# A change to a kernel

A Trainium2 kernel in raw Bass. Each change is traced through the code before it is run; then its result is given, and at the end why.

## The inputs

From the reference program:

~~~python
kernel_name = 'mk_early_fusion_embed_d1_tok_img256_r4_73974f'
~~~

The reference program's inputs, by name, type and shape:

~~~text
x: float32 [64, 64, 64, 3]
x_txt: int32 [64, 77]
L0_tok_fc0_w: float32 [3, 32]
L0_tok_fc0_b: float32 [32]
L0_tok_ln0_g: float32 [32]
L0_tok_ln0_b: float32 [32]
L0_tok_w1r: float32 [4, 32, 32, 12, 12]
L0_tok_w1i: float32 [4, 32, 32, 12, 12]
L0_tok_w2r: float32 [4, 32, 32, 12, 12]
L0_tok_w2i: float32 [4, 32, 32, 12, 12]
L0_tok_conv_w: float32 [4, 32, 32]
L0_tok_conv_b: float32 [4, 32]
L0_tok_ln_g: float32 [4, 32]
L0_tok_ln_b: float32 [4, 32]
L0_tok_fc1_w: float32 [32, 128]
L0_tok_fc1_b: float32 [128]
L0_tok_fc2_w: float32 [128, 64]
L0_tok_fc2_b: float32 [64]
L0_tok_fc3_w: float32 [64, 1]
L0_tok_fc3_b: float32 [1]
L0_txt_token_emb: float32 [8000, 64]
L0_txt_instr_emb: float32 [1024, 64]
L0_txt_arg_emb: float32 [1024, 64]
L0_txt_gamma: float32 [64]
L0_txt_beta: float32 [64]
L0_attn_W_qkv: float32 [192, 64]
L0_attn_W_proj: float32 [64, 64]
L0_attn_b_proj: float32 [64]
L0_attn_temperature: float32 [1]
L0_ffn_route_id: int32 [64]
L0_ffn_Wi: float32 [128, 64]
L0_ffn_bi: float32 [128]
L0_ffn_Wr: float32 [2, 16, 128, 128]
L0_ffn_br: float32 [2, 16, 128]
L0_ffn_Ws: float32 [2, 1, 128, 128]
L0_ffn_bs: float32 [2, 1, 128]
L0_ffn_Wo: float32 [64, 128]
L0_ffn_bo: float32 [64]
~~~

## The kernel

This version passes the check below. Parts that the changes do not touch are left out, as marked.

~~~python
import numpy as np
import concourse.bass as bass
from concourse import mybir
from contextlib import ExitStack
F32 = mybir.dt.float32
I32 = mybir.dt.int32
ALU = mybir.AluOpType
ACT = mybir.ActivationFunctionType
AX = mybir.AxisListType
IMGS, Y, X, C = 64, 64, 64, 32
PAIRS = IMGS // 2
KX, KYH = 12, 12
KY = 2 * KYH
MODES = KYH * KX
LAYERS = 4
CH = C // 2
STEM = 0
COUPLES = PAIRS // 2
TRIG = 2 * KX
# ... lines 20 to 25 left out
ROWBUFS = 4
# ... lines 27 to 30 left out
def waits_apart(eng, passed):
    eng.sem_inc(passed, 1)
# ... lines 33 to 49 left out
def token_network(nc, t, tokens):
    with ExitStack() as ctx:
        def sb(name, shape, dt=F32):
            return ctx.enter_context(nc.sbuf_tensor(name, shape, dt))
        def sem(name):
            return ctx.enter_context(nc.semaphore(name))
        h_dram = nc.dram_tensor("h_scratch", [PAIRS, 128, 16 * 128], F32).ap()
        g_dram = nc.dram_tensor("g_scratch", [IMGS, KY, 2, 2, 6 * CH * 2], F32).ap()
        wsb = sb("wsb", [128, MODES, 2, C])
        xsb = sb("xsb", [128, MODES, IMGS])
        hc = [sb(f"hc{p}", [128, 16, 128]) for p in range(2)]
# ... lines 61 to 67 stand in the diff
        zt = [sb(f"zt{h}", [128, 2, 512]) for h in range(2)]
        var = [sb(f"var{u}", [128, 16]) for u in range(2)]
        rstd = [sb(f"rstd{u}", [128, 16]) for u in range(2)]
        mhalf = sb("mhalf", [128, 16])
        sums, root, inv, step = ([sb(f"{n}{h}", [128, 2, 16]) for h in range(2)] for n in ("sums", "root", "inv", "step"))
        wmean = sb("wmean", [128, WCH, 2])
        gs = [sb(f"gs{n}", [2 * IMGS, 2, KX // 2, 2, CH]) for n in range(ROWBUFS)]
        xin = [sb(f"xin{p}", [128, 2, 128]) for p in range(2)]
        a1 = sb("a1", [128, 4, 512])
        a2 = [sb(f"a2{k}", [128, 2, 512]) for k in range(2)]
        hst = [wsb[:, 16 * p:16 * p + 16].rearrange("p m s c -> p (m s c)") for p in range(2)]
        ident = sb("ident", [128, 128])
        d1 = sb("d1", [128, 2, 2 * KX, 2])
        cy = sb("cy", [128, KY])
        gbx = sb("gbx", [128, LAYERS, 2, C])
        dyi = sb("dyi", [128, 2, 32])
        ex = sb("ex", [128, 128])
        sgn = sb("sgn", [128, 1])
        cw = sb("cw", [128, LAYERS, 2 * C])
        cwm = sb("cwm", [128, LAYERS, 2])
        cwl = sb("cwl", [128, 2 * C])
        cb = sb("cb", [64, LAYERS, C])
        cbm = sb("cbm", [64, LAYERS])
        f0 = sb("f0", [128, C, 16])
# ... lines 92 to 94 left out
        fc1 = sb("fc1", [128, 128])
        fc1b = sb("fc1b", [128, 1])
# ... lines 97 to 115 left out
        ps = ctx.enter_context(nc.psum_tensor("ps", [128, 8, 512], F32))
# ... lines 117 to 129 left out
        passed = sem("passed")
        zeroed = sem("zeroed")
# ... lines 132 to 155 left out
        z_psr = sem("z_psr")
        zb_ready = [sem(f"zb_ready{c}") for c in range(2)]
        zl_psr = sem("zl_psr")
# ... lines 159 to 161 left out
        gt_in = [sem(f"gt_in{p}") for p in range(2)]
# ... lines 163 to 165 left out
        g_out = [sem(f"g_out{n}") for n in range(ROWBUFS)]
        gt_ready = sem("gt_ready")
# ... lines 168 to 178 left out
        tnorm = sem("tnorm")
        trstd_ready = sem("trstd_ready")
        txt_out = sem("txt_out")
        block = ctx.enter_context(nc.Block())
        loads = [(f0, t["fc0"]), (cb, t["conv_b"]), (cw, t["conv_w"]), (gbx, t["gbx"]), (lnp, t["lnp"]), (stem_gb, t["stem_gb"]),
                 (ident, t["ident"]), (d1, t["d1"]), (cy, t["cy"])]
        late_loads = [(dyi, t["dyi"]), (ex, t["ex"]), (sgn, t["sgn"]), (fc1, t["fc1_w"]), (fc1b, t["fc1_b"]),
                      (fc2, t["fc2_w"]), (fc2b, t["fc2_b"]), (fc3, t["fc3_w"]), (fc3b, t["fc3_b"])]
        CONSTS = 16
        TNORM = 16
        NCONST = 16 * len(loads)
        NLATE = 16 * len(late_loads)
        def rank(s, g):
            return s * PAIRS + g
# ... lines 193 to 195 left out
        def stored(eng, s, r):
            if r >= ROWBUFS:
                eng.wait_ge(g_out[r % ROWBUFS], 32 * (KY // ROWBUFS * (s - 1) + r // ROWBUFS))
        def z_part(tile, c, n):
            return tile[0:64 + 2 * TRIG].rearrange("k e (c n) -> k c e n", n=16)[:, c:c + n]
        def z_part_last(tile, c, n):
            return tile[0:64 + 2 * TRIG].rearrange("k e (v c r) -> k c (e v) r", v=2, r=8)[:, c:c + n]
# ... lines 203 to 205 left out
        def _(sp):
            for dst, src in loads:
                sp.dma_start(dst[:], src[:]).then_inc(const_in, 16)
            sp.wait_ge(xin_ones, 2)
            def load_x(i, p):
                for u in range(2):
                    sp.dma_start(xin[p][64 * u:64 * u + 48], t["x"][bass.ds(2 * i + p, 1), u]
                                 .rearrange("a k j n -> (a k) j n")).then_inc(xin_in[p], 16)
            for p in range(2):
                load_x(0, p)
            for dst, src in late_loads:
# ... lines 217 to 223 stand in the diff
                    waits_apart(sp, passed)
                sp.dma_start(wsb[:, bass.ds(i * WCH, WCH)], t["w"][bass.ds(s, 1), :, bass.ds(i * WCH, WCH)]
                             .rearrange("a p m s c -> (a p) m s c")).then_inc(w_in, 16)
            def h_half(g, h):
                return h_dram[bass.ds(g, 1), :, 1024 * h:1024 * h + 1024].rearrange("a p n -> (a p) n")
            def store_h(s, g, h):
                sp.wait_ge(hc_ready, 4 * rank(s, g) + 2 * h + 2)
                waits_apart(sp, passed)
                sp.dma_start(h_half(g, h), ho[h][:].rearrange("p a n -> p (a n)")).then_inc(h_out[h], 16)
            def load_h(b, g, h):
                sp.dma_start(hc[b][:, 8 * h:8 * h + 8, :].rearrange("p a n -> p (a n)"), h_half(g, h)
# ... lines 235 to 241 stand in the diff
                g = 2 * i + p
                if behind(i, p, h, 0, 2):
                    if p == 0 and h == 0:
                        load_w(0, i)
                    if h == 1 and (nxt := behind(i, p, 0, -4, 2)):
                        sp.wait_ge(main_ready, 2 * rank(0, g) + 2)
                        waits_apart(sp, passed)
# ... lines 249 to 252 left out
            def between(s, final):
                for h in range(2):
                    sp.wait_ge(h_out[h], 16 * PAIRS * s)
                waits_apart(sp, passed)
                for b in range(2 if final else 1):
                    for h in range(2):
                        load_h(b, b, h)
                for r in range(KY):
                    row = (s - 1) * KY + r
                    sp.wait_ge(gs_ready, row + 1)
                    waits_apart(sp, passed)
                    for b in range(2):
                        sp.dma_start(g_dram[:, r, :, b, :],
                                     gs[r % ROWBUFS][64 * b:64 * b + IMGS].rearrange("i g x s c -> i g (x s c)")
                                     ).then_inc(g_out[r % ROWBUFS], 16)
                for n in range(ROWBUFS):
# ... lines 269 to 280 stand in the diff
                    g = 2 * i + p
                    if p == 0 and h == 0 and behind(i, p, h, 0, 2):
                        load_w(s, i)
                    if nxt := where(i, p, h, -2):
                        sp.wait_ge(main_ready, 2 * rank(s, g) + h + 1)
# ... lines 286 to 292 stand in the diff
                        for lag in (3, 2):
                            if c := where(i, p, h, lag):
                                store_h(s, *c)
                each_step(sp, step, 2, 2)
            def last_pass(s):
                between(s, True)
                def step(i, p, h):
# ... lines 300 to 306 stand in the diff
                        waits_apart(sp, passed)
                        load_h(p, *nxt)
                    if h == 0 and (c := behind(i, p, 1, 4, 2)):
                        n = 2 * c[0] + c[1]
                        sp.wait_ge(hst_ready, 2 * n + 2)
                        waits_apart(sp, passed)
                        for m in range(2):
                            for k in range(2):
                                for u in range(2):
                                    row = 32 * (2 * k + u)
                                    sp.dma_start(
                                        tokens[bass.ds(2 * n + m, 1)].rearrange("a y x -> (a y) x")[0:Y]
# ... lines 319 to 326 left out
            with sp.Fori(1, LAYERS) as s:
                layer_pass(s)
            last_pass(LAYERS)
# ... lines 330 to 333 left out
        def _(pe):
# ... lines 335 to 346 left out
            def widen(s, b, g, h):
                q = 2 * rank(s, g) + h
                pe.wait_ge(norm_ready, 2 * q if is_last(s) else 2 * q - 2)
                if h == 0:
                    if is_last(s):
                        pe.wait_ge(zl_ready, 8 * g + 8)
                    else:
                        for c in range(2):
                            pe.wait_ge(zb_ready[c], rank(s, g) - PAIRS + 1)
                for u in range(2):
                    k = slice(64 * u, 64 * u + 2 * TRIG)
                    nc.tensor.matmul(main_ps(s, h, u), ex[k], zb[b][k, h, :],
                                     start=True, stop=False, skip_group_check=True, tile_position=(64 * u, 0))
            def conv(s, b, g, h):
                if is_last(s):
                    pe.wait_ge(h_in[b][h], 16 * ((LAYERS - 1) * PAIRS * (1 - b) + (g - b) // 2 + 1) if isinstance(g, int)
                               else loaded_last(b, g))
                else:
                    pe.wait_ge(h_in[b][h], 16 * (rank(s, g) - PAIRS + 1))
                if isinstance(g, int) and g == 0 and h == 0:
                    pe.wait_ge(cw_ready, s)
                waits_apart(pe, passed)
                for r in range(8):
                    for u in range(2):
                        for m in range(2):
                            k = slice(64 * u, 64 * u + 64)
# ... lines 373 to 377 left out
            def modes(z, b, k, col):
                for c in range(2):
# ... lines 380 to 386 stand in the diff
                if first == 0:
                    pe.wait_ge(gt_ready, rank(s, g) - PAIRS + 1)
                    pe.wait_ge(x_ready, PAIRS * s if isinstance(g, int) and g < 3 else rank(s, g) - 2)
                    waits_apart(pe, passed)
                for k in range(first, end):
                    last = modes(z_mid, 0, k, k)
                if end == 16:
                    last.then_inc(z_psr, 1)
            def i1_last(b, g, h, e):
                if h == 0 and e == 0:
                    pe.wait_ge(gt_ready, rank(LAYERS, g) - PAIRS + 1)
                if isinstance(g, int):
                    at_least(pe, zl_ready, 8 * g + 4 * h + 2 * e)
                waits_apart(pe, passed)
                for k in range(4):
                    last = modes(z_last, b, 8 * h + 4 * e + k, k)
                last.then_inc(zl_psr, 1)
            def turn(s, b, g, h, k):
                n = 4 * rank(s, g) + 2 * h
# ... lines 406 to 410 left out
                for a in range(4):
                    src = hp[b][:, :, :, :, 8 * h + 4 * k + a].rearrange("p u c v -> p (u c v)")
                    last = nc.tensor.transpose(t_mid[:, 128 * a:128 * a + 128], src, ident[:])
                last.then_inc(t_ready, 1)
            def turn_last(g, h, k):
# ... lines 416 to 418 left out
                for a in range(4):
                    src = zt[h][:].rearrange("p u (n r) -> p (u n) r", r=8)[:, :, 2 * a + k]
                    last = nc.tensor.transpose(t_last[:, 128 * a:128 * a + 128], src, ident[:])
                last.then_inc(t_ready, 1)
            def f1(s, b, g, j):
                if j == 0 and s is STEM:
                    pe.wait_ge(norm_ready, 4 * g + 4)
                elif j == 0:
                    pe.wait_ge(hp_ready, 4 * rank(s, g) + 4)
# ... lines 428 to 437 left out
            def f2(s, b, g, m):
                if m == 0:
                    pe.wait_ge(a_ready, 4 * rank(s, g) + 4)
# ... lines 441 to 499 left out
            def mix(s):
                pe.wait_ge(x_ready, PAIRS * s)
                pe.wait_ge(w_cent, COUPLES * s)
                waits_apart(pe, passed)
                for r in range(KY):
                    row = (s - 1) * KY + r
                    if r >= ROWBUFS:
                        pe.wait_ge(gs_ready, row - ROWBUFS + 1)
                        waits_apart(pe, passed)
# ... lines 509 to 516 left out
                pe.wait_ge(gs_ready, KY * s)
            def fc1_rows(g, h, k):
                n = 4 * g + 2 * h + k
                pe.wait_ge(hc_ready, 4 * PAIRS * LAYERS + n + 1)
                at_least(pe, a2_ready, n)
                pe.wait_ge(zl_ready, batches_before(g, h, k))
                for y in range(4):
                    rows = slice(32 * y, 32 * y + 32)
# ... lines 525 to 583 left out
        def _(act):
            act.wait_ge(const_in, NCONST)
            act.wait_ge(consts_ready, CONSTS)
            def square(s, g, h, u):
# ... lines 588 to 590 left out
                if is_last(s):
                    dst = sql[u][:, :, 0:C, :].rearrange("p v c r -> p v (c r)")
                else:
                    dst = sq[u][:, 0:C, :].rearrange("p (v c) n -> p v (c n)", v=2)
                nc.scalar.activation(dst, main_ps(s, h, u).rearrange("p (v n) -> p v n", v=2), ACT.Square
                                     ).then_inc(sq_ready, 1)
            def gelu(s, g, h, u):
                if u == 0 and h == 0:
                    act.wait_ge(a_psr, 4 * rank(s, g))
                if u == 0 and h == 1:
                    act.wait_ge(t_ready, 4 * rank(s, g))
                act.wait_ge(zt_ready, 4 * (rank(s, g) - PAIRS) + 2 * h + u + 1)
                nc.scalar.activation(hp_unit(0, h, u), zt[h][:, u].rearrange("p (n r) -> p n r", r=8), ACT.Gelu
                                     ).then_inc(hp_ready, 1)
            def hc_copy(s, g, h, k):
                if k == 0:
                    at_least(act, h_out[h], 16 * rank(s, g))
                act.wait_ge(t_ready, 4 * rank(s, g) + 2 * h + k + 1)
                dst = ho[h][:, 4 * k:4 * k + 4].rearrange("p a n -> p (a n)")
                if s is STEM:
                    nc.scalar.activation(dst, t_mid, ACT.Identity, bias=stem_gb[:, 1:2], scale=stem_gb[:, 0:1]).then_inc(hc_ready, 1)
                else:
                    nc.scalar.copy(dst, t_mid).then_inc(hc_ready, 1)
# ... lines 614 to 616 left out
            def affine(g, h, k):
                act.wait_ge(t_ready, 4 * rank(LAYERS, g) + 2 * h + k + 1)
                nc.scalar.activation(ho[h][:, 4 * k:4 * k + 4].rearrange("p a n -> p (a n)"), t_last, ACT.Identity,
                                     bias=lnp[:, 1:2], scale=lnp[:, 0:1]).then_inc(hc_ready, 1)
            def a_copy(s, b, g, j):
                act.wait_ge(a_psr, 4 * rank(s, g) + j + 1)
                nc.scalar.copy(asb[b][:, :, 8 * j:8 * j + 8, :].rearrange("p x g s -> p g x s"),
                               a_ps.rearrange("p (g x s) -> p g x s", g=8, s=2)).then_inc(a_ready, 1)
            def z_copy(s, g):
                act.wait_ge(z_psr, rank(s, g) - PAIRS + 1)
                nc.scalar.copy(z_part(zb[0], CH, CH), z_mid[1][0:64 + 2 * TRIG].rearrange("k (c e n) -> k c e n", c=CH, e=2)
                               ).then_inc(zb_ready[1], 1)
            def x_copy(s, g):
                act.wait_ge(x_psr, rank(s, g) + 1)
                dst, src = xsb[:, :, bass.ds(2 * g, 2)], x_ps.rearrange("p (m k) -> p k m", m=2)
                if s is STEM:
# ... lines 633 to 645 stand in the diff
                    g, t, old = 2 * i + p, where(i, p, h, 2), behind(i, p, h, 3, 2)
                    if behind(i, p, h, 0, 2):
                        square(STEM, g, h, 0)
                        square(STEM, g, h, 1)
# ... lines 650 to 662 left out
            def layer(s):
                def even(i, p):
# ... lines 665 to 671 left out
                    if here:
                        square(s, here[0], 0, 1)
                    if old:
# ... lines 675 to 688 stand in the diff
                        square(s, here[0], 1, 0)
                        square(s, here[0], 1, 1)
                    if old:
# ... lines 692 to 701 left out
            def conv_weights(s):
                act.wait_ge(main_ready, 2 * PAIRS * s)
                nc.scalar.copy(cwl[:], cw[:, bass.ds(s - 1, 1)].rearrange("p a n -> p (a n)")).then_inc(cw_ready, 1)
            def gelu1(g, h, k):
                act.wait_ge(f1_psr, 4 * g + 2 * h + k + 1)
                for u in range(2):
                    nc.scalar.activation(a1[:, 2 * u:2 * u + 2, :], f1_ps[:, 2 * u:2 * u + 2, :], ACT.Gelu, bias=fc1b[:]
# ... lines 709 to 727 left out
            stem()
            act.sem_inc(hp_ready, 4 * PAIRS)
            act.wait_ge(late_in, NLATE)
# ... lines 731 to 737 stand in the diff
            for h in range(2):
                act.wait_ge(h_out[h], 16 * PAIRS * LAYERS)
            last_pass(LAYERS)
        @block.vector
        def _(dve):
            def text_rows():
# ... lines 744 to 754 left out
                link(v.tensor_tensor(top[0][:, PAD:], add[0][:, PAD:], pos, ALU.mult))
# ... lines 756 to 761 left out
                for half in range(2):
                    k, r, w = TH * half, slice(64 * half, 64 * half + 64), TH if half == 0 else TXT - TH
                    for m, src in enumerate((state[r, k:k + w], add[b][r, PAD + k:PAD + k + w], args[r, k:k + w])):
                        v.tensor_copy(idx[r, m, 0:w], src).then_inc(idx_ready, 1)
# ... lines 766 to 782 left out
            def text_end(n):
                v, wide = nc.vector, [128, TH, 64]
                if n == 0:
                    dve.wait_ge(trstd_ready, 1)
                    v.tensor_tensor(emb[:], emb[:], tstat[:].unsqueeze(2).to_broadcast(wide), ALU.mult).then_inc(tnorm, 1)
                if n == 1:
                    dve.wait_ge(tnorm, TNORM - 2)
                    v.tensor_tensor(emb[:], emb[:], txt_gb[:, 0:1, :].to_broadcast(wide), ALU.mult).then_inc(tnorm, 1)
# ... lines 791 to 800 left out
            for n, (tile, mean, shape) in enumerate(small):
                nc.vector.tensor_reduce(mean, tile, axis=AX.X, op=ALU.add).then_inc(small_step, 1)
                dve.wait_ge(small_step, 2 * n + 1)
                nc.vector.tensor_scalar(mean, mean, 1.0 / C, None, ALU.mult).then_inc(small_step, 1)
# ... lines 805 to 811 left out
            nc.vector.tensor_scalar(stem_gb[:, 3:4], stem_gb[:, 3:4], float(Y * X), None, ALU.mult).then_inc(consts_ready, 1)
            for gain in (gbx[:, :, 0, :], lnp[:, 0:1], stem_gb[:, 0:1], stem_gb[:, 2:3]):
                nc.vector.tensor_scalar(gain, gain, float(np.sqrt(C)), None, ALU.mult).then_inc(consts_ready, 1)
            nc.vector.memset(ps[:, 5:7, :], 0.0).then_inc(consts_ready, 1)
            dve.wait_ge(consts_ready, CONSTS - 1)
            nc.vector.tensor_scalar(cb[:], cb[:], float(Y * X), None, ALU.mult).then_inc(consts_ready, 1)
            dve.wait_ge(consts_ready, CONSTS)
            def reduce(s, g, h, u):
                n = 4 * rank(s, g) + 2 * h + u
                dve.wait_ge(sq_ready, n + 1)
                if s is STEM:
                    at_least(dve, root_ready, 2 * g + h - 1)
                    dst, src = sums[h][:, u], sq[u][:].rearrange("p c n -> p n c")
                    nc.vector.tensor_reduce(dst, src, axis=AX.X, op=ALU.add).then_inc(var_ready, 1)
                    return
                at_least(dve, rstd_ready, n - 1)
                if is_last(s):
                    dst, src = var[u][:].rearrange("p (v r) -> p v r", v=2), sql[u][:].rearrange("p v c r -> p v r c")
                else:
                    dst, src = var[u][:], sq[u][:].rearrange("p c n -> p n c")
                nc.vector.tensor_reduce(dst, src, axis=AX.X, op=ALU.add).then_inc(var_ready, 1)
            def normalise(s, g, h, u):
                n = 4 * rank(s, g) + 2 * h + u
                dve.wait_ge(rstd_ready, n + 1)
                if is_last(s):
                    dve.wait_ge(t_ready, 2 * (2 * rank(s, g) + h) - 2)
                    by_px = lambda tile: tile.rearrange("p (v c r) -> p v c r", v=2, c=C)
                    scale = rstd[u][:].rearrange("p (v r) -> p v r", v=2).unsqueeze(2).to_broadcast([128, 2, C, 8])
                else:
                    at_least(dve, hp_ready, n - 3)
                    by_px = lambda tile: tile.rearrange("p (c n) -> p c n", c=C)
                    scale = rstd[u][:].unsqueeze(1).to_broadcast([128, C, 16])
                nc.vector.tensor_tensor(by_px(zt[h][:, u]), by_px(main_ps(s, h, u)), scale, ALU.mult).then_inc(norm_ready, 1)
            def stem_scale(g, h):
# ... lines 846 to 850 left out
                v.tensor_tensor(step[h][:], inv[h][:], inv[h][:], ALU.mult).then_inc(newton, 1)
                dve.wait_ge(newton, 4 * q + 2)
                v.scalar_tensor_tensor(step[h][:], step[h][:], -0.5, sums[h][:], ALU.mult, ALU.mult).then_inc(newton, 1)
                dve.wait_ge(newton, 4 * q + 3)
                v.scalar_tensor_tensor(inv[h][:], step[h][:], 1.5, inv[h][:], ALU.add, ALU.mult).then_inc(newton, 1)
            def stem_normalise(b, g, h, u):
# ... lines 857 to 860 left out
                nc.vector.tensor_tensor(hp[b][:, u, :, :, 8 * h:8 * h + 8],
                                        main_ps(STEM, h, u).rearrange("p (c v r) -> p c v r", v=2, r=8),
                                        inv[h][:, u].rearrange("p (v r) -> p v r", v=2).unsqueeze(1).to_broadcast([128, C, 2, 8]),
                                        ALU.mult).then_inc(norm_ready, 1)
            def channels(s, which):
                return gbx[:, bass.ds(s, 1), which, :].rearrange("p a c -> p (a c)")
            def gain(s, g, h, u):
                z = zt[h][:, u].rearrange("p (c n) -> p c n", c=C)
                dve.wait_ge(norm_ready, 4 * rank(s, g) + 2 * h + u + 1)
                nc.vector.tensor_tensor(z, z, channels(s, 0).unsqueeze(2).to_broadcast([128, C, 16]), ALU.mult
                                        ).then_inc(gain_ready, 1)
            def bias(s, g, h, u):
                z = zt[h][:, u].rearrange("p (c n) -> p c n", c=C)
                dve.wait_ge(gain_ready, 4 * rank(s, g) + 2 * h + u + 1)
                nc.vector.tensor_tensor(z, z, channels(s, 1).unsqueeze(2).to_broadcast([128, C, 16]), ALU.add
                                        ).then_inc(zt_ready, 1)
            def z_copy(s, g):
                dve.wait_ge(z_psr, rank(s, g) - PAIRS + 1)
                nc.vector.tensor_copy(z_part(zb[0], 0, CH), z_mid[0][0:64 + 2 * TRIG].rearrange("k (c e n) -> k c e n", c=CH, e=2)
                                      ).then_inc(zb_ready[0], 1)
            def z_copy_last(b, g, h, e):
                dve.wait_ge(zl_psr, 4 * g + 2 * h + e + 1)
                for c in range(2):
# ... lines 884 to 895 stand in the diff
                if not (isinstance(i, int) and i == 0 and s is STEM):
                    dve.wait_ge(w_cent, COUPLES * s + i)
                nc.vector.tensor_reduce(wmean[:], wsb[:, bass.ds(i * WCH, WCH)],
# ... lines 899 to 955 left out
            def last_pass(s):
                def step(i, p, h):
# ... lines 958 to 962 left out
                    if c:
                        normalise(s, *c, 1)
# ... lines 965 to 971 stand in the diff
                        z_copy_last(1 - p, *nxt, 1)
                    if behind(i, p, h, 0, 2):
# ... lines 974 to 983 left out
                nc.vector.tensor_scalar(hst[b][:, 512 * h:512 * h + 512], f3_ps, fc3b[:], None, ALU.add).then_inc(hst_ready, 1)
            def mix(s):
                for r in range(KY):
                    stored(dve, s, r)
                    dve.wait_ge(mix_ready, (s - 1) * KY + r + 1)
                    copy = nc.vector.tensor_copy(gs[r % ROWBUFS][:].rearrange("i g a s c -> i g (a s) c"),
                                                 ps[:, r % ROWBUFS, 0:KX * C].rearrange("i (n g c) -> i g n c", g=2, c=CH))
                    if r == 0:
                        copy.then_inc(gs_part, 1)
                        dve.wait_ge(gs_part, s)
                        dc = gs[0][0:IMGS, :, 0, 0, :]
                        copy = nc.vector.tensor_tensor(dc, dc, cb[:, bass.ds(s - 1, 1), :]
                                                       .rearrange("p a (g c) -> p (a g) c", g=2), ALU.add)
                    copy.then_inc(gs_ready, 1)
            stem()
            dve.wait_ge(x_ready, PAIRS)
            nc.vector.tensor_scalar(xsb[:, 0, :], xsb[:, 0, :], stem_gb[:, 3:4], None, ALU.add).then_inc(dc_ready, 1)
            dve.sem_inc(gain_ready, 4 * PAIRS)
            text_norm()
            dve.wait_ge(late_in, NLATE)
            with dve.Fori(1, LAYERS) as s:
                mix(s)
# ... lines 1006 to 1021 stand in the diff
                pool.wait_ge(var_ready, 4 * rank(s, g) + 2 * h + u + 1)
                nc.gpsimd.tensor_tensor(rstd[u][:], var[u][:], mhalf[:], ALU.pow).then_inc(rstd_ready, 1)
            def w_centre(s, i):
                k = COUPLES * s + i
                chunk = wsb[:, bass.ds(i * WCH, WCH)]
# ... lines 1027 to 1029 left out
                waits_apart(pool, passed)
                nc.gpsimd.tensor_scalar(wmean[:], wmean[:], 1.0 / C, None, ALU.mult).then_inc(w_sub, 1)
# ... lines 1032 to 1035 left out
                waits_apart(pool, passed)
                nc.gpsimd.tensor_tensor(chunk[:, :, 0, :], chunk[:, :, 0, :], sgn[:].unsqueeze(2).to_broadcast([128, WCH, C]),
                                        ALU.mult).then_inc(w_cent, 1)
            def run_pass(s, final=False):
                def step(i, p, h):
                    if behind(i, p, h, 0, 2):
                        for u in range(2):
                            rstds(s, 2 * i + p, h, u)
                        if p == 0 and h == 1 and not final:
# ... lines 1045 to 1055 left out
            def gather(first, count):
                for k, c in [divmod(n, TH) for n in range(first, first + count)]:
                    dst = emb[:, c, :] if k == 0 else [tile[:, c - at.start, :] for at, tile in (rows1, rows2)[k - 1]
                                                       if at.start <= c < at.stop][0]
                    nc.gpsimd.indirect_dma_start(
                        out=dst, out_offset=None, in_=t[("token_emb", "instr_emb", "arg_emb")[k]],
                        in_offset=bass.IndirectOffsetOnAxis(ap=idx[:, k, c:c + 1], axis=0)).then_inc(gathered, 16)
            stem()
            pool.sem_inc(rstd_ready, 4 * PAIRS)
# ... lines 1065 to 1074 left out
def attention_and_experts(nc, t, tokens, out):
    with ExitStack() as ctx:
        def sb(name, shape, dt=F32):
            return ctx.enter_context(nc.sbuf_tensor(name, shape, dt))
        def sem(name):
            return ctx.enter_context(nc.semaphore(name))
# ... lines 1081 to 1127 left out
        ps = ctx.enter_context(nc.psum_tensor("pst", [128, 8, 512], F32))
# ... lines 1129 to 1190 left out
        def _(sp):
            for dst, name in loads:
                sp.dma_start(dst[:], t[name]).then_inc(t_const, 16)
# ... lines 1194 to 1200 left out
            for dst, name in expert_loads:
                sp.dma_start(dst[:], t[name]).then_inc(t_experts, 16)
            sp.wait_ge(t_setup, 4)
            def step(i, p, b):
                if b == 0 and at(i, p, 0, 0):
                    if not (isinstance(i, int) and i == 0):
                        sp.wait_ge(h1_ready, num(i, p) - 1)
                        waits_apart(sp, t_passed)
                    load(xr[p], i, p, xr_in[p])
                if b == 0 and at(i, p, 0, 0) and (c := at(i, p, 0, -6)):
                    sp.wait_ge(xn_ready, num(i, p) + 1)
                    waits_apart(sp, t_passed)
                    load(xs[p], c[0], c[1], xs_in[p])
                if b == 2 and (c := at(i, p, 0, 6)):
                    sp.wait_ge(fin_ready, num(c[0], c[1]) + 1)
                    waits_apart(sp, t_passed)
# ... lines 1217 to 1223 left out
        def _(pe):
# ... lines 1225 to 1227 left out
            def front1(i, p):
# ... lines 1229 to 1231 left out
                waits_apart(pe, t_passed)
# ... lines 1233 to 1249 left out
            def scores(i, p, b):
# ... lines 1251 to 1255 left out
                waits_apart(pe, t_passed)
                for h in range(2):
                    for m in range(2):
                        rows = slice(64 * h, 64 * h + 64)
# ... lines 1260 to 1284 left out
            def back_o(i, p):
                g = num(i, p)
                pe.wait_ge(osb_ready, g + 1)
                pe.wait_ge(q_ready, min(g + 3, PAIRS) if isinstance(g, int) else g + 3)
                waits_apart(pe, t_passed)
# ... lines 1290 to 1360 left out
        def _(act):
# ... lines 1362 to 1391 left out
            def oT_copy(i, p):
                act.wait_ge(oT_psr, num(i, p) + 1)
                nc.scalar.copy(oT[0:64].rearrange("d b n -> d (b n)"), fr_ps[0][0:64, 0:384]).then_inc(oT_ready, 1)
            def yT_copy(i, p):
                act.wait_ge(yT_psr, num(i, p) + 1)
                nc.scalar.copy(yT[0:64].rearrange("d b n -> d (b n)"), ff_ps[0:64, 0:384]).then_inc(yT_ready, 1)
# ... lines 1398 to 1436 left out
        def _(dve):
# ... lines 1438 to 1449 left out
            nc.vector.tensor_scalar(hmask[:], hmask[:], temp[:], None, ALU.mult).then_inc(t_setup, 1)
            def norm(x, n, sq, st, mu, va, chain, base, va_ready, g, free):
# ... lines 1452 to 1454 left out
                nc.vector.tensor_scalar(mu[:], st[:], 1.0 / 64, None, ALU.mult).then_inc(chain, 1)
# ... lines 1456 to 1459 left out
                nc.vector.tensor_tensor(sq[:], n[:], n[:], ALU.mult).then_inc(chain, 1)
                dve.wait_ge(chain, base + 4 * g + 4)
                nc.vector.tensor_reduce(va[:], sq[:], axis=AX.X, op=ALU.add).then_inc(va_ready, 1)
            def norm_end(n, rs, rs_ready, n_ready, g):
                dve.wait_ge(rs_ready, 2 * g + 2)
                nc.vector.tensor_tensor(n[:], n[:], rs[:].unsqueeze(2).to_broadcast([128, 3, 64]), ALU.mult).then_inc(n_ready, 1)
# ... lines 1466 to 1484 left out
            def o_norm(i, p):
# ... lines 1486 to 1491 left out
                nc.vector.tensor_tensor(osb[:].rearrange("p b (h d) -> p (b h) d", h=HEADS),
                                        sums[:, :, 0:HD], rden[:].unsqueeze(2).to_broadcast([128, 3 * HEADS, HD]),
                                        ALU.mult).then_inc(osb_ready, 1)
# ... lines 1495 to 1512 left out
            def final(i, p):
# ... lines 1514 to 1547 left out
        def _(pool):
            pool.wait_ge(t_setup, 6)
            def power(va, rs, va_ready, rs_ready, i, p):
                g = num(i, p)
                pool.wait_ge(va_ready, g + 1)
                waits_apart(pool, t_passed)
                nc.gpsimd.tensor_scalar(va[:], va[:], 1.0 / 64, EPS, ALU.mult, ALU.add).then_inc(rs_ready, 1)
                pool.wait_ge(rs_ready, 2 * g + 1)
                nc.gpsimd.tensor_tensor(rs[:], va[:], mh[:], ALU.pow).then_inc(rs_ready, 1)
            def keys(i, p, m):
# ... lines 1558 to 1562 left out
                nc.gpsimd.tensor_tensor(km[p][:, m], kT[:, m:m + 1, :].to_broadcast(wide), hmask[:].unsqueeze(2).to_broadcast(wide),
                                        ALU.mult).then_inc(km_ready, 1)
# ... lines 1565 to 1594 left out
def layouts(inp):
# ... lines 1596 to 1625 left out
    out["fc1_w"] = np.tile(f("L0_tok_fc1_w"), (4, 1))
# ... lines 1627 to 1640 left out
    rows = lambda a: np.concatenate([a, np.zeros((128 - len(a),) + a.shape[1:])])
# ... lines 1642 to 1652 left out
    for n, k in enumerate(("wq", "wk", "wv")):
        out[k] = np.tile(rows(f("L0_attn_W_qkv")[64 * n:64 * n + 64].T), (1, 1 if k == "wv" else 2))
    out["wp"] = rows(np.concatenate([f("L0_attn_W_proj").T, f("L0_attn_b_proj")[None]]))
    out["wi"] = rows(f("L0_ffn_Wi").T)
# ... lines 1657 to 1662 left out
    kx, n64 = np.arange(KX), np.arange(64)
# ... lines 1664 to 1666 left out
    d1 = np.zeros((2, 64, 2, 2, KX, 2))
    ex = np.zeros((2, KX, 2, 2, 64))
    weight = np.where(kx == 0, 1.0, 2.0)[:, None] / (64 * 64)
    for m in range(2):
        d1[m, :, 0, m, :, 0], d1[m, :, 0, m, :, 1] = np.cos(tx), -np.sin(tx)
# ... lines 1672 to 1678 stand in the diff
    by_u = lambda a: np.concatenate([a.reshape(KY, 2, 8, 2, 2).transpose(0, 3, 1, 4, 2).reshape(KY, 2, 32), np.zeros((8, 2, 32))])
    out["dyi"] = np.tile(np.concatenate([by_u(np.cos(ty.T)), by_u(-np.sin(ty.T))]), (2, 1, 1))
    out["sgn"] = np.tile([1.0, -1.0], 2 * C)[:, None]
    out["ident"] = np.eye(128)
    return {k: np.ascontiguousarray(v, dtype=v.dtype if v.dtype.kind == "i" else np.float32) for k, v in out.items()}
def kernel(**inputs):
    import concourse.bacc as bacc
    from concourse.bass_utils import run_bass_kernel_spmd
    nc = bacc.Bacc("TRN2", target_bir_lowering=False, num_devices=1)
    arrays = {f"in_{k}": v for k, v in layouts(inputs).items()}
    t = {k[3:]: nc.dram_tensor(k, v.shape, mybir.dt.from_np(v.dtype), kind="ExternalInput").ap()
         for k, v in arrays.items()}
    out = nc.dram_tensor("out", [IMGS, TOK, 64], F32, kind="ExternalOutput").ap()
    tokens = nc.dram_tensor("tokens", [IMGS, TOK, 64], F32).ap()
# ... lines 1693 to 1696 left out
~~~

## The check

Each version is built for the chip and then run in the instruction-level simulator with its race detector on. The run must end, and the outputs must be finite and agree with the reference within bounds. A version can fail by a data race, a semaphore race, a deadlock, NaN or inf, wrong values, a read of memory that it has not written, or a refusal by the build. The simulator fills memory that was never written with NaN and refuses most reads of bytes that still belong to an earlier tile.

## Change 1, to the kernel above

~~~diff
--- before.py
+++ after.py
@@ -61,7 +61,8 @@
         ho = [sb(f"ho{h}", [128, 8, 128]) for h in range(2)]
         hp = [sb(f"hp{p}", [128, 2, C, 2, 16]) for p in range(2)]
         zb = [sb(f"zb{p}", [128, 2, 512]) for p in range(2)]
-        gt = [sb(f"gt{p}", [128, 2, KX, 2, CH]) for p in range(2)]
+        gin = sb("gin", [128, 2, KX, 2, CH])
+        gt = [sb(f"gt{p}", [128, CH, 4, 2, KX // 2]) for p in range(2)]
         asb = [sb(f"asb{p}", [128, 2 * KX, C, 2]) for p in range(2)]
         sq = [sb(f"sq{u}", [128, C + 1, 16]) for u in range(2)]
         sql = [sb(f"sql{u}", [128, 2, C + 1, 8]) for u in range(2)]
@@ -217,7 +218,7 @@
                 sp.dma_start(dst[:], src[:]).then_inc(late_in, 16)
             for dst, name in ((state[:], "state"), (pos, "pos"), (txt_gb[:], "txt_gb")):
                 sp.dma_start(dst, t[name]).then_inc(txt_in, 16)
-            sp.wait_ge(zeroed, 2)
+            sp.wait_ge(zeroed, 1)
             def load_w(s, i):
                 if not (isinstance(i, int) and i == 0 and isinstance(s, int) and s == 0):
                     sp.wait_ge(w_cent, s * COUPLES + i)
@@ -235,7 +236,7 @@
                              ).then_inc(h_in[b][h], 16)
             def load_gt(b, g):
                 for c in range(2):
-                    sp.dma_start(gt[b][64 * c:64 * c + KY].rearrange("k m x s c -> k m (x s c)"),
+                    sp.dma_start(gin[64 * c:64 * c + KY].rearrange("k m x s c -> k m (x s c)"),
                                  g_dram[bass.ds(2 * g, 2), :, c].rearrange("m k b n -> k m (b n)")
                                  ).then_inc(gt_in[b], 16)
             def stem_step(i, p, h):
@@ -269,12 +270,9 @@
                     sp.wait_ge(g_out[n], 32 * (KY // ROWBUFS) * s)
                     waits_apart(sp, passed)
                 load_gt(0, 0)
-                if final:
-                    load_gt(1, 1)
-                else:
-                    sp.wait_ge(z_psr, (s - 1) * PAIRS + 1)
-                    waits_apart(sp, passed)
-                    load_gt(0, 1)
+                sp.wait_ge(gt_ready, (s - 1) * PAIRS + 1)
+                waits_apart(sp, passed)
+                load_gt(1 if final else 0, 1)
             def layer_pass(s):
                 between(s, False)
                 def step(i, p, h):
@@ -286,7 +284,7 @@
                         waits_apart(sp, passed)
                         load_h(0, *nxt)
                     if h == 1 and behind(i, p, h, 0, 2) and (nxt := where(i, p, 0, -4)):
-                        sp.wait_ge(z_psr, rank(s, g) + 1 - PAIRS + 1)
+                        sp.wait_ge(gt_ready, rank(s, g) + 1 - PAIRS + 1)
                         waits_apart(sp, passed)
                         load_gt(0, nxt[0])
                     if h == 0:
@@ -300,7 +298,7 @@
                     g = 2 * i + p
                     if behind(i, p, h, 0, 2) and (nxt := where(i, p, h, -4)):
                         if h == 0:
-                            sp.wait_ge(zl_psr, 4 * g + 4)
+                            sp.wait_ge(gt_ready, rank(s, g) + 1 - PAIRS + 1)
                             waits_apart(sp, passed)
                             load_gt(p, nxt[0])
                         sp.wait_ge(main_ready, 2 * rank(s, g) + h + 1)
@@ -380,7 +378,7 @@
                     for u in range(2):
                         rows = slice(64 * c, 64 * c + 64)
                         last = nc.tensor.matmul(z[c][64 * u:64 * u + 2 * TRIG, 32 * col:32 * col + 32],
-                                                gt[b][rows, :, :, :, k].rearrange("k m x s -> k (m x s)"), dyi[rows, u, :],
+                                                gt[b][rows, k].rearrange("k n s a -> k (n s a)"), dyi[rows, u, :],
                                                 start=True, stop=True, tile_position=(64 * c, 64 * u))
                 return last
             def i1(s, g, first, end):
@@ -633,13 +631,16 @@
                     nc.scalar.activation(dst, src, ACT.Copy, scale=stem_gb[:, 2:3]).then_inc(x_ready, 1)
                 else:
                     nc.scalar.copy(dst, src).then_inc(x_ready, 1)
-            def gt_part1(s, g, c):
-                if c == 0:
+            def coefficients(s, g, part):
+                rows = gin[:].rearrange("k m (b a) s c -> k s c (m b) a", a=KX // 2)
+                if part == 0:
                     act.wait_ge(gt_in[0], 32 * (rank(s, g) - PAIRS + 1))
-                src, dst = gt[0][64 * c:64 * c + KY], gt[0][64 * c + 32:64 * c + 32 + KY]
-                nc.scalar.copy(dst[:, :, :, 0, :], src[:, :, :, 1, :])
-                last = nc.scalar.mul(dst[:, :, :, 1, :], src[:, :, :, 0, :], -1.0)
-                if c == 1:
+                    for n in range(2):
+                        nc.scalar.copy(gt[0][:, :, :, n, :], rows[:, n])
+                src, dst = slice(64 * part, 64 * part + KY), slice(64 * part + 32, 64 * part + 32 + KY)
+                nc.scalar.copy(gt[0][dst, :, :, 0, :], rows[src, 1])
+                last = nc.scalar.mul(gt[0][dst, :, :, 1, :], rows[src, 0], -1.0)
+                if part == 1:
                     last.then_inc(gt_ready, 1)
             def stem():
                 def step(i, p, h):
@@ -675,14 +676,14 @@
                         gelu(s, old[0], 1, 0)
                         hc_copy(s, old[0], 0, 0)
                     if here and nxt:
-                        gt_part1(s, nxt[0], 0)
+                        coefficients(s, nxt[0], 0)
                     if old:
                         gelu(s, old[0], 1, 1)
                         hc_copy(s, old[0], 0, 1)
                     if older:
                         x_copy(s, older[0])
                     if here and nxt:
-                        gt_part1(s, nxt[0], 1)
+                        coefficients(s, nxt[0], 1)
                 def odd(i, p):
                     here, old, nxt = (where(i, p, 0, lag) for lag in (0, 2, -2))
                     if here:
@@ -731,7 +732,7 @@
             with act.Fori(1, LAYERS) as s:
                 conv_weights(s)
                 for c in range(2):
-                    gt_part1(s, 0, c)
+                    coefficients(s, 0, c)
                 z_copy(s, 0)
                 layer(s)
             conv_weights(LAYERS)
@@ -884,12 +885,15 @@
                     nc.vector.tensor_copy(z_part_last(zb[b], CH * c + 8 * h + 4 * e, 4),
                                           z_last[c][0:64 + 2 * TRIG].rearrange("k (c n r) -> k c n r", c=4, r=8)
                                           ).then_inc(zl_ready, 1)
-            def gt_part1(b, g):
+            def coefficients(b, g):
+                rows = gin[:].rearrange("k m (b a) s c -> k s c (m b) a", a=KX // 2)
                 dve.wait_ge(gt_in[b], 16 * (g - b) + 32 + 32 * (LAYERS - 1) * PAIRS * (1 - b))
+                for n in range(2):
+                    nc.vector.tensor_copy(gt[b][:, :, :, n, :], rows[:, n])
                 for c in range(2):
-                    src, dst = gt[b][64 * c:64 * c + KY], gt[b][64 * c + 32:64 * c + 32 + KY]
-                    nc.vector.tensor_copy(dst[:, :, :, 0, :], src[:, :, :, 1, :])
-                    last = nc.vector.tensor_scalar(dst[:, :, :, 1, :], src[:, :, :, 0, :], -1.0, None, ALU.mult)
+                    src, dst = slice(64 * c, 64 * c + KY), slice(64 * c + 32, 64 * c + 32 + KY)
+                    nc.vector.tensor_copy(gt[b][dst, :, :, 0, :], rows[src, 1])
+                    last = nc.vector.tensor_scalar(gt[b][dst, :, :, 1, :], rows[src, 0], -1.0, None, ALU.mult)
                 last.then_inc(gt_ready, 1)
             def w_sum(s, i):
                 dve.wait_ge(w_in, 16 * (COUPLES * s + i + 1))
@@ -965,7 +969,7 @@
                     if nxt:
                         z_copy_last(1 - p, *nxt, 0)
                     if h == 1 and (soon := where(i, p, 0, -4)):
-                        gt_part1(p, soon[0])
+                        coefficients(p, soon[0])
                     if behind(i, p, h, 0, 2):
                         reduce(s, 2 * i + p, h, 0)
                     if nxt:
@@ -1006,16 +1010,15 @@
                 z_copy(s, 0)
                 layer(s)
             mix(LAYERS)
-            gt_part1(0, 0)
+            coefficients(0, 0)
             for h in range(2):
                 for e in range(2):
                     z_copy_last(0, 0, h, e)
-            gt_part1(1, 1)
+            coefficients(1, 1)
             last_pass(LAYERS)
         @block.gpsimd
         def _(pool):
-            for tile in gt:
-                nc.gpsimd.memset(tile[:], 0.0).then_inc(zeroed, 1)
+            nc.gpsimd.memset(gin[:], 0.0).then_inc(zeroed, 1)
             pool.wait_ge(const_in, NCONST)
             pool.wait_ge(consts_ready, CONSTS)
             def rstds(s, g, h, u):
@@ -1672,7 +1675,7 @@
         d1[m, :, 1, m, :, 0], d1[m, :, 1, m, :, 1] = -np.sin(tx), -np.cos(tx)
         ex[m, :, 0, m], ex[m, :, 1, m] = weight * np.cos(tx.T), -weight * np.sin(tx.T)
     out["d1"] = d1.reshape(128, 2, TRIG, 2)
-    ex = ex.reshape(2, KX // 2, 2, 2, 128).transpose(0, 2, 1, 3, 4).reshape(2 * TRIG, 128)
+    ex = ex.reshape(2, KX // 2, 2, 2, 128).transpose(0, 2, 3, 1, 4).reshape(2 * TRIG, 128)
     out["ex"] = np.tile(np.concatenate([ex, np.zeros((16, 128))]), (2, 1))
     by_y = lambda a: a.reshape(16, 2, 2, KY).transpose(1, 2, 0, 3).reshape(Y, KY)
     out["cy"] = np.concatenate([by_y(np.cos(ty)), by_y(np.sin(ty))])
~~~

### Trace

1. Hunks in order.
 - Allocation: new `gin` [128,2,12,2,16]; `gt[p]` becomes [128,16,4,2,6].
 - SP start wait: `zeroed` 2 to 1.
 - `load_gt`: destination `gin`, still counted in `gt_in[b]`.
 - `between`: the second load waits `gt_ready`; it was unguarded in the final pass and guarded by `z_psr` in the others.
 - `layer_pass`: `z_psr` wait becomes `gt_ready`.
 - SP last pass: `zl_psr` wait becomes `gt_ready`.
 - `modes`: stationary operand is `gt[b][rows, k]`.
 - ACT: `coefficients` replaces `gt_part1` (definition, two calls in `even`, one before `layer`).
 - DVE: `coefficients` likewise, with three call sites.
 - Pool: one memset, of `gin`.
 - Host: `ex` transposed differently.

2. Allocation. Each gt tile was 2*12*2*16*4 = 3072 B and is 16*4*2*6*4 = 3072 B now. `gin` adds 3072 B. Lines with further tiles are left out, so the total cannot be formed, and the growth is small.

3. Initial bytes. Does anything read gt rows that nobody wrote? PE reads rows 64c..64c+63. The memset of gt is gone, but `gt[0][:, :, :, n, :]` for n = 0, 1 writes all 128 partitions and both s planes. The DVE version does the same for gt[1]. The source rows 24..63 and 88..127 of `gin` come from the memset, and no DMA touches them. SP waits `zeroed` >= 1 before its loads, and readers wait `gt_in`, so the memset precedes every read. One memset gives exactly 1, so the printed wait is met.

4. Layout. `rows` is [k, s, c, (m b), a]. In `gin` m has stride 384 and b stride 192 with count 2, so the two merge. `rows[:, n]` is [128,16,4,6] with steps 1, 192, 32; the destination is [128,16,4,6] with steps 48, 12, 1. That is a partition dim and three free dims on each side. `gt[b][rows, k]` is 48 contiguous elements per partition, and 48 = 2*TRIG matches the output rows.
 Derived rows: s=0 takes `rows[src, 1]`, s=1 takes minus `rows[src, 0]`, the same signs as before. Source rows 0..23 and 64..87 go to 32..55 and 96..119, legal quadrant starts.

5. Does `ex` agree with the new row order? `ex` is [m, kx, s, m', 64], reshaped to [m, a, b, s, 128] with kx = 2a+b. The old transpose gave m, b, a, s, matching stored x = 6b+a then s. The new one, (0,2,3,1,4), gives m, b, s, a. The stationary order is (n s a) with n = (m b). They match. Each k keeps its own matmuls and its own columns of `z[c]`, so `z_part` is unaffected.

6. `gin` reuse in layers. s=1: load pair 0; ACT waits `gt_in[0]` >= 32*(32-32+1) = 32. Part 1 increments `gt_ready` to 1. SP waits (1-1)*32+1 = 1, then loads pair 1.
 At step g=0, h=1 SP waits 32+0+1-32+1 = 2, which is coefficients of pair 1, then loads pair 2. At g=10 it waits 12, pair 11, then loads pair 12. At g=29 it waits 31, pair 30, then loads pair 31. One load is outstanding at a time, so two pairs cannot mix in `gt_in[0]`.
 At the pass boundary, load pair 0 follows all `gs_ready` rows, and `mix` on PE waits `x_ready` PAIRS*s, after `i1` of pair 31 waited its `gt_ready`. The last read of `gin` is therefore ordered before.

7. The `z_psr` wait left SP. What now keeps ACT from overwriting gt[0] while PE still reads pair g? ACT runs coefficients(0), then `z_copy(s, 0)`, which waits `z_psr` >= rank-PAIRS+1, then `layer`. In `even` at pair g the call is for `nxt` = g+1. For g=0, `z_copy(s, 0)` has already waited for the final `i1` matmul of pair 0. For g>0 the ACT copy of pair g belongs between the two calls; its line in `odd` is left out, but pair g's square in `even` needs main_ps, whose `widen` waits both `zb_ready` for pair g. `zb_ready[0]` and `[1]` come after `z_psr` of g. The square of pair g is printed before the coefficients calls or in the omitted lines just before, so the read is finished first. This closes by data dependence.

8. Last pass. DVE coefficients(0,0) waits 16*0+32+32*3*32 = 3104 = 32*97, matching 96 earlier loads plus one. `gt_ready` reaches 97, and SP waits 3*32+1 = 97 before `load_gt(1, 1)`. coefficients(1,1) waits 32 and gives 98.
 SP at g=0, h=0 waits 128+0+1-32+1 = 98, then loads pair 2 with `gt_in[0]`. DVE at g=0, h=1 waits 16*2+32+3072 = 3136 = 32*98. At g=29 SP waits 127 (pair 30), then loads pair 31.
 gt[p] reuse: coefficients(g+2) at step g, h=1 follows `z_copy_last` of pair g, whose last one waits `zl_psr` >= 4g+4. Pair 0's four precede `last_pass`; for g>0 they are in step g-1. So DVE holds the ordering that SP dropped.

9. Could the new SP waits close a cycle? In layers SP at (g,1) waits for ACT coefficients(g+1), after `hc_copy(g-1, 0, ·)` in `even`. That copy needs h_out[0] through pair g-2, stored at SP step (g-1,0). The old wait, `z_psr` of g+1, itself needed `gt_ready` of g+1, so the layer wait is weaker. In the last pass coefficients(g+1) is issued at DVE step (g-1,1), whose printed loads come from earlier SP steps. No cycle appears.

10. A new kind of overlap: on ACT the full copy writes gt rows 32..55 and 96..119, then `copy` and `mul` write them again, with no wait between. DVE repeats this. Is it a race? It is write after write on one engine, not read after write: both read `gin` only, and no one reads gt before `gt_ready`. The Trainium skill's ScalarE and VectorE pages call these queues strict FIFO, and the VectorE page says a following op that is not held may start earlier. It measures stale reads after writes, and does not give a write-after-write result. With equal per-element rate and in-order streaming the later write should land later, but whether the race detector accepts the pair is not settled by a printed line. This stays open.

11. Producer to PE: only the last instruction increments `gt_ready`, covering earlier ones on the same in-order engine. Ownership moves from ACT to DVE at 96 to 97; DVE reaches it only after `gt_in` past all of ACT's work, so increments from two engines do not mix.

12. Weighing. Layout, counts, buffer reuse and initial bytes close. The riskiest new access is the rewrite of rows 32..55 of gt after the full copy, supported by the FIFO queue and by `last.then_inc(gt_ready, 1)` as the only release to PE, though not by an explicit wait. The forecast is a pass, with a data race on that rewrite as the main alternative.

Verdict before the run: it passes the check (chance of passing: 68 in 100).

### Result

The version failed with a data race.

~~~text
RaceCondition: Single-core race (core 0)
WRITE(gt0) without proper synchronization with prior op WRITE(gt0) which is Activation instruction #482, but this WRITE is only synchronized with Activation instructions through #480.
Prior Instruction I-7823 : ACT TensorCopy wait:S[gt_in0]>=R[Activation_tmp_7820] out=[dt.float32@gt0_set:[[768, 128], [12, 64], [1, 6]]] in=[dt.float32@gin_set:[[768, 128], [1, 16], [32, 24]]] 
Current Instruction I-7825 : ACT TensorCopy out=[dt.float32@gt0_set+24576:[[768, 24], [12, 64], [1, 6]]] in=[dt.float32@gin_set+16:[[768, 24], [1, 16], [32, 24]]] 
~~~

## Trying a fix

Step 10 found it. I-7823 is the full copy into gt0 and I-7825, at +24576 = 32 * 768, its rewrite of rows 32..55; Activation is synchronized only through #480, not #482. DVE's `coefficients` repeats it. Disjoint 32-row bands remove the overlap without waits.

~~~diff
--- before.py
+++ after.py
@@ -636,7 +636,7 @@
                 if part == 0:
                     act.wait_ge(gt_in[0], 32 * (rank(s, g) - PAIRS + 1))
-                    for n in range(2):
-                        nc.scalar.copy(gt[0][:, :, :, n, :], rows[:, n])
-                src, dst = slice(64 * part, 64 * part + KY), slice(64 * part + 32, 64 * part + 32 + KY)
+                src, dst = slice(64 * part, 64 * part + 32), slice(64 * part + 32, 64 * part + 64)
+                for n in range(2):
+                    nc.scalar.copy(gt[0][src, :, :, n, :], rows[src, n])
                 nc.scalar.copy(gt[0][dst, :, :, 0, :], rows[src, 1])
                 last = nc.scalar.mul(gt[0][dst, :, :, 1, :], rows[src, 0], -1.0)
@@ -889,8 +889,8 @@
                 rows = gin[:].rearrange("k m (b a) s c -> k s c (m b) a", a=KX // 2)
                 dve.wait_ge(gt_in[b], 16 * (g - b) + 32 + 32 * (LAYERS - 1) * PAIRS * (1 - b))
-                for n in range(2):
-                    nc.vector.tensor_copy(gt[b][:, :, :, n, :], rows[:, n])
                 for c in range(2):
-                    src, dst = slice(64 * c, 64 * c + KY), slice(64 * c + 32, 64 * c + 32 + KY)
+                    src, dst = slice(64 * c, 64 * c + 32), slice(64 * c + 32, 64 * c + 64)
+                    for n in range(2):
+                        nc.vector.tensor_copy(gt[b][src, :, :, n, :], rows[src, n])
                     nc.vector.tensor_copy(gt[b][dst, :, :, 0, :], rows[src, 1])
                     last = nc.vector.tensor_scalar(gt[b][dst, :, :, 1, :], rows[src, 0], -1.0, None, ALU.mult)
~~~

Each gt row and s plane is now written once per pair, so neither engine has a rewrite to order. Source rows 24..31 and 88..95 of gin are zero from the memset, so the padding rows become zeros or negative zeros and stay initialized. Counts, `gt_ready` and space are unchanged. The remaining risk is a hidden fault in the new SP waits or in gt reuse, where ordering on ACT rests on a left-out `z_copy` call. A pass is likely. Chance of passing: 85 in 100.

The patched version passed the check.

The pass shows that disjoint 32-row bands remove the rewrite on ACT and, in the same patch, on DVE; neither hunk was tested alone, and the patched version was not run on a chip. It cures the fault: each byte of gt is written once per pair and no wait is added. The change's layout and single `gin` stay. It costs eight instructions per pair instead of six. A wait on the full copies before the rewrites would be another remedy; it was not run.

## Why change 1 failed

The check wants a ScalarE write ordered after the completion of an earlier ScalarE write to the same bytes; the message reports that order as missing between I-7823 and I-7825. Before the change `gt_part1` met it within a pair without a wait between its writes: its two writes in each call went to different s planes of rows the DMA did not fill.

Whether a chip is harmed is unclear: the Trainium skill calls ScalarE strict FIFO, and its measured same-engine hazard is a stale read after a write.

The trace in hindsight. Step 10 found the exact pair, "the full copy writes gt rows 32..55 and 96..119, then `copy` and `mul` write them again, with no wait between", and left it open. Step 12 then called it "supported by the FIFO queue" and forecast a pass. In-order issue was taken as enough for the detector, although starting in order does not mean that the first write has finished when the second begins. Step 10 also cites the wrong pages for the strict FIFO queues: the PSUM and TensorE pages state it.

The printed code pointed the other way. Where `mix` writes `gs[0]` and then updates `dc` in the same tile, it puts `copy.then_inc(gs_part, 1)` and `dve.wait_ge(gs_part, s)` between two DVE instructions. That case is also a read after write, but it shows that program order alone was not relied on there.

The counts in steps 6 and 8 recount correctly, and the patched version passed with them unchanged.

To carry over. When a change replaces disjoint writes by a full-tile write followed by a partial rewrite on the same engine, look for a wait between the two that covers the first write, or make the writes disjoint again. Under this race detector FIFO order alone does not order overlapping ScalarE writes; the message shows no case on another engine.
